# A change to a kernel

A Trainium2 kernel in Tile for eight cores. Each change is traced through the code before it is run; then its result is given, and at the end why.

## The inputs

From the reference program:

~~~python
kernel_name = 'mk_vit_tower_d1_tok_img1024_r4_126472'
~~~

The reference program's inputs, by name, type and shape, before any split over the cores:

~~~text
x: bfloat16 [16, 4, 128, 256]
L0_tok_w1: bfloat16 [32, 128]
L0_tok_b1: bfloat16 [32]
L0_tok_w2: bfloat16 [512, 32]
L0_tok_b2: bfloat16 [512]
L0_attn_Wq: bfloat16 [256, 256]
L0_attn_Wk: bfloat16 [256, 256]
L0_attn_Wv: bfloat16 [256, 256]
L0_attn_Wo: bfloat16 [256, 256]
L0_attn_rel_emb: bfloat16 [32, 16]
L0_ffn_Wg: bfloat16 [256, 8]
L0_ffn_bg: bfloat16 [8]
L0_ffn_W1: bfloat16 [8, 256, 1024]
L0_ffn_b1: bfloat16 [8, 1024]
L0_ffn_W2: bfloat16 [8, 1024, 256]
L0_ffn_b2: bfloat16 [8, 256]
~~~

## The kernel

This version passes the check below.

~~~python
import numpy as np
import ml_dtypes
import concourse.bass as bass
import concourse.tile as tile
from concourse import mybir
from concourse.libnrt import PhysicalAddress
from concourse.replica_groups import get_dma_mask_from_physical, logical_to_physical_core_id
BF = mybir.dt.bfloat16
F32 = mybir.dt.float32
ALU = mybir.AluOpType
ACT = mybir.ActivationFunctionType
AX = mybir.AxisListType
NB, G, C, D = 2, 4, 128, 256
NE, HID = 8, 1024
NS = 512
EPS_LN = 1e-5
EPS_MOE = 1e-12
def input_shard_spec():
    return {"x": (("core_a", "core_b", "hbm"), None, None, None)}
def _buckets():
    rel = np.arange(-127, 128)
    nb = 16
    out = (rel > 0).astype(np.int32) * nb
    a = np.abs(rel)
    rp = np.maximum(a, 1).astype(np.float32)
    large = 8 + (np.log(rp / np.float32(8)) / np.float32(np.log(128 / 8)) * np.float32(8)).astype(np.float32)
    large = np.minimum(np.floor(large + np.float32(1e-5)).astype(np.int32), nb - 1)
    return out + np.where(a < 8, a, large)
def _consts_a():
    ident = np.eye(128)
    oh = np.zeros((128, 256))
    oh[_buckets(), np.arange(255)] = 1.0
    return np.concatenate([ident, oh], 1).astype(ml_dtypes.bfloat16)
def _consts_b():
    p = np.arange(128)
    anti = np.eye(128)[::-1]
    tri = (p[:, None] < p[None, :]).astype(np.float64)
    iota = np.broadcast_to(np.arange(512)[None, :] - 256, (128, 512)).astype(np.float64)
    iota8 = np.broadcast_to(np.arange(8)[None, :], (128, 8)).astype(np.float64)
    ones = np.ones((128, 128))
    krow = np.where(p % 32 == 16, -1.0, 0.0)[:, None] * np.ones((1, 2))
    return np.concatenate([anti, tri, iota, ones, krow, iota8], 1).astype(ml_dtypes.bfloat16)
def kernel(tc, ins, outs):
    nc = tc.nc
    out = outs[0]
    cda = nc.inline_tensor(_consts_a(), name="kconsts_a")
    cdb = nc.inline_tensor(_consts_b(), name="kconsts_b")
    import contextlib
    with contextlib.ExitStack() as es:
        sb = es.enter_context(tc.sbuf_pool(name="sb", bufs=1))
        wk = es.enter_context(tc.sbuf_pool(name="wk", bufs=2))
        pacc = es.enter_context(tc.psum_pool(name="pacc", bufs=1))
        pp = es.enter_context(tc.psum_pool(name="pp", bufs=2))
        def ps(shape, dt=F32):
            return pp.tile(shape, dt, name="ps", tag="ps", bufs=2)
        def pq(shape, dt=F32):
            return pp.tile(shape, dt, name="pq", tag="pq", bufs=4)
        def warm(n):
            junk = pq([128, 512])
            for _ in range(n):
                nc.tensor.matmul(junk[:], lhsT=ident, rhs=xs[:, 0, 0:2, :].rearrange("p g d -> p (g d)"), start=True, stop=True, skip_group_check=True)
        xs = sb.tile([128, NB, G, D], BF, name="xs")
        csta = sb.tile([128, 384], BF, name="csta")
        cstb = sb.tile([128, 906], BF, name="cstb")
        w1r = sb.tile([32, 128], BF, name="w1r")
        w2r = sb.tile([128, 128], BF, name="w2r")
        b1c = sb.tile([32, 1], BF, name="b1c")
        b2g = sb.tile([128, 4], BF, name="b2g")
        rel = sb.tile([32, 16], BF, name="rel")
        wr = [sb.tile([128, 2, 256], BF, name=f"wr{i}") for i in range(4)]
        Hk = sb.tile([128, 16, 128], BF, name="Hk")
        W1 = [sb.tile([128, 2, HID], BF, name=f"W1_{e}") for e in range(NE)]
        W2 = [sb.tile([128, 8, D], BF, name=f"W2_{e}") for e in range(NE)]
        wg = sb.tile([128, 2, NE], BF, name="wg")
        bgb = sb.tile([128, NE], BF, name="bgb")
        fb1 = sb.tile([128, HID], BF, name="fb1")
        nc.vector.memset(fb1[:], 0.0)
        fb2 = sb.tile([8, D], BF, name="fb2")
        x = ins["x"]
        nc.sync.dma_start(out=csta[:], in_=cda[:, :])
        nc.gpsimd.dma_start(out=rel[:], in_=ins["L0_attn_rel_emb"][:, :])
        nc.scalar.dma_start(out=w1r[:], in_=ins["L0_tok_w1"][:, :])
        nc.sync.dma_start(out=xs[:].rearrange("c b g d -> c (b g) d"), in_=x[:, :, :, :].rearrange("b g c d -> c (b g) d"))
        nc.gpsimd.dma_start(out=w2r[:], in_=ins["L0_tok_w2"][:, :].rearrange("(c g) h -> c (g h)", g=4))
        nc.gpsimd.dma_start(out=b1c[:], in_=ins["L0_tok_b1"][:].unsqueeze(1))
        nc.gpsimd.dma_start(out=b2g[:], in_=ins["L0_tok_b2"][:].rearrange("(c g) -> c g", g=4))
        for i, n in enumerate(["Wq", "Wk", "Wv", "Wo"]):
            nc.sync.dma_start(out=wr[i][:], in_=ins["L0_attn_" + n][:, :].rearrange("(c p) d -> p c d", p=128))
        nc.sync.dma_start(out=cstb[:], in_=cdb[:, :])
        nc.sync.dma_start(out=wg[:], in_=ins["L0_ffn_Wg"][:, :].rearrange("(k p) e -> p k e", p=128))
        nc.sync.dma_start(out=bgb[:], in_=ins["L0_ffn_bg"][:].partition_broadcast(128))
        nc.sync.dma_start(out=fb1[0:8, :], in_=ins["L0_ffn_b1"][:, :])
        nc.sync.dma_start(out=fb2[:], in_=ins["L0_ffn_b2"][:, :])
        for e in range(NE):
            nc.sync.dma_start(out=W1[e][:], in_=ins["L0_ffn_W1"][e, :, :].rearrange("(k p) h -> p k h", p=128))
            nc.sync.dma_start(out=W2[e][:], in_=ins["L0_ffn_W2"][e, :, :].rearrange("(c p) d -> p c d", p=128))
        ident = csta[:, 0:128]
        oneh = csta[:, 128:384]
        anti = cstb[:, 0:128]
        tri = cstb[:, 128:256]
        iota = cstb[:, 256:768]
        onesb = cstb[:, 768:896]
        krow = cstb[:, 896:897]
        iota8 = cstb[:, 898:906]
        qkpad = [sb.tile([128, 2, 16, 32], BF, name=f"qkpad{i}") for i in range(2)]
        nc.gpsimd.memset(qkpad[0][:], 0.0)
        nc.gpsimd.memset(qkpad[1][:], 0.0)
        vaug = [sb.tile([128, 16, 17], BF, name=f"vaug{b}") for b in range(NB)]
        mpad = [sb.tile([128, 4, 128], BF, name=f"mpad{b}") for b in range(NB)]
        for b in range(NB):
            nc.gpsimd.memset(vaug[b][:], 1.0)
            nc.gpsimd.memset(mpad[b][:], 0.0)
        onef = sb.tile([128, 1], F32, name="onef")
        nc.vector.memset(onef[:], 1.0)
        ind8 = sb.tile([128, NE, 256], BF, name="ind8")
        nc.gpsimd.tensor_copy(ind8[:], ident[:, 0:8].unsqueeze(2).to_broadcast([128, NE, 256]))
        mhalf = sb.tile([128, 1], F32, name="mhalf")
        nc.vector.memset(mhalf[:], -0.5)
        ETY = mybir.EngineType
        es.enter_context(tc.manual_schedule(engines={ETY.PE, ETY.Activation, ETY.DVE, ETY.Pool}))
        hbs = [None] * 4
        tpws = [None] * 4
        def hankel(i, lo=0, hi=32):
            if lo == 0:
                hbs[i] = pq([128, 32, 16])
            for kk in range(lo, hi):
                k0 = 32 * i + kk
                nc.tensor.matmul(hbs[i][:, kk, :], lhsT=oneh[0:32, k0:k0 + 128], rhs=rel[:], start=(kk == 0), stop=True, skip_group_check=True)
        def hk_evac(i):
            nc.scalar.copy(Hk[:, :, 32 * i:32 * i + 32], hbs[i][:].rearrange("p k h -> p h k"))
        w1t = sb.tile([128, 32], BF, name="w1t")
        w2t = sb.tile([32, 4, 128], BF, name="w2t")
        wT = [qkpad[0], qkpad[1], sb.tile([128, 2, 256], BF, name="wTv"), sb.tile([128, 2, 256], BF, name="wTo")]
        def weight_t(i):
            tpw = (pq if i < 2 else ps)([128, 2, 256], BF)
            for dk in range(2):
                for ec in range(2):
                    nc.tensor.transpose(tpw[:, dk, ec * 128:(ec + 1) * 128], wr[i][:, ec, dk * 128:(dk + 1) * 128], ident)
            tpws[i] = tpw
        def wt_evac(i):
            tpw = tpws[i]
            if i < 2:
                dst = qkpad[i][:, :, :, 0:16]
                src = tpw[:].rearrange("p k (h c) -> p k h c", c=16)
                if i == 0:
                    nc.scalar.mul(dst, src, 0.25)
                else:
                    nc.scalar.copy(dst, src)
            else:
                nc.scalar.copy(wT[i][:], tpw[:])
        tp = ps([128, 32], BF)
        nc.tensor.transpose(tp[:], w1r[:], ident[:32, :32])
        nc.vector.tensor_copy(w1t[:], tp[:])
        hankel(0)
        hk_evac(0)
        hankel(1)
        hk_evac(1)
        aps = ps([128, NB, 32])
        for b in range(NB):
            for g in range(G):
                for dj in range(2):
                    nc.tensor.matmul(aps[:, b, :], lhsT=xs[:, b, g, dj * 128:(dj + 1) * 128], rhs=w1t[:],
                                     start=(g == 0 and dj == 0), stop=(g == G - 1 and dj == 1))
        asb = sb.tile([128, NB, 32], F32, name="asb")
        nc.vector.tensor_copy(asb[:], aps[:])
        weight_t(0)
        wt_evac(0)
        hps = ps([32, NB])
        for b in range(NB):
            nc.tensor.matmul(hps[:, b:b + 1], lhsT=asb[:, b, :], rhs=onef[:], start=True, stop=True)
        tp = ps([32, 4, 128], BF)
        for g in range(4):
            nc.tensor.transpose(tp[:, g, :], w2r[:, g * 32:(g + 1) * 32], ident)
        weight_t(1)
        hankel(2, 0, 8)
        pre = sb.tile([32, NB], F32, name="pre")
        nc.vector.tensor_scalar(pre[:], hps[:], 1.0 / D, b1c[:], ALU.mult, ALU.add)
        sq = sb.tile([32, NB], F32, name="sq")
        nc.vector.scalar_tensor_tensor(sq[:], pre[:], 0.044715, pre[:], ALU.mult, ALU.mult)
        nc.vector.scalar_tensor_tensor(sq[:], sq[:], 1.0, pre[:], ALU.add, ALU.mult)
        nc.vector.tensor_scalar(w2t[:], tp[:], 0.5, 0.0, ALU.mult, ALU.add)
        th = sb.tile([32, NB], F32, name="th")
        nc.scalar.activation(th[:], sq[:], ACT.Tanh, scale=0.7978845608028654)
        wt_evac(1)
        hh = sb.tile([32, NB], BF, name="hh")
        nc.vector.scalar_tensor_tensor(hh[:], th[:], 1.0, pre[:], ALU.add, ALU.mult)
        lps = ps([128, NB, G])
        for g in range(G):
            nc.tensor.matmul(lps[:, :, g], lhsT=w2t[:, g, :], rhs=hh[:], start=True, stop=True)
        hankel(2, 8, 32)
        lg = sb.tile([128, NB, G], F32, name="lg")
        nc.vector.tensor_tensor(lg[:], lps[:], b2g[:].unsqueeze(1).to_broadcast([128, NB, G]), ALU.add)
        mx = sb.tile([128, NB], F32, name="mx")
        nc.vector.tensor_reduce(mx[:], lg[:], AX.X, ALU.max, negate=True)
        ex = sb.tile([128, NB, G], F32, name="ex")
        sm = sb.tile([128, NB], F32, name="sm")
        for b in range(NB):
            nc.scalar.activation(ex[:, b, :], lg[:, b, :], ACT.Exp, bias=mx[:, b:b + 1], accum_out=sm[:, b:b + 1])
        rsm = sb.tile([128, NB], F32, name="rsm")
        hk_evac(2)
        hankel(3)
        hk_evac(3)
        diag = sb.tile([128, NB, G, 128], BF, name="diag")
        acc = [pacc.tile([128, D], F32, name=f"acc{b}")[:] for b in range(NB)]
        wts = sb.tile([128, NB, G], F32, name="wts")
        def gate(b, g, two):
            if two:
                nc.vector.tensor_scalar(diag[:, b, g, :], ident, ex[:, b, g:g + 1], rsm[:, b:b + 1], ALU.mult, ALU.mult)
            else:
                nc.vector.tensor_scalar(diag[:, b, g, :], ident, wts[:, b, g:g + 1], 0.0, ALU.mult, ALU.add)
            nc.tensor.matmul(acc[b], lhsT=diag[:, b, g, :], rhs=xs[:, b, g, :], start=(g == 0), stop=False,
                             skip_group_check=True)
        def gate_w(b):
            nc.vector.tensor_scalar(wts[:, b, :], ex[:, b, :], rsm[:, b:b + 1], 0.0, ALU.mult, ALU.add)
        nc.vector.reciprocal(rsm[:, 0:1], sm[:, 0:1])
        gate(0, 0, True)
        gate_w(0)
        gate(0, 1, True)
        nc.vector.reciprocal(rsm[:, 1:2], sm[:, 1:2])
        gate(0, 2, False)
        gate_w(1)
        gate(0, 3, False)
        for g in range(G):
            gate(1, g, False)
        weight_t(2)
        weight_t(3)
        wt_evac(2)
        wt_evac(3)
        sts = {}
        def bn(b, n):
            st = sb.tile([128, 6], F32, name=f"st{n}{b}")
            nc.vector.bn_stats(st[:], acc[b])
            sts[b, n] = st
        mvs, rss = {}, {}
        def aggregate(b, n):
            mv = sb.tile([128, 2], F32, name=f"mv{n}{b}")
            nc.vector.bn_aggr(mv[:], sts[b, n][:])
            mvs[b, n] = mv
        def rstd(b, n):
            rs = sb.tile([128, 1], F32, name=f"rs{n}{b}")
            nc.vector.tensor_scalar(rs[:], mvs[b, n][:, 1:2], EPS_LN, 0.0, ALU.add, ALU.add)
            nc.gpsimd.tensor_tensor(rs[:], rs[:], mhalf[:], ALU.pow)
            rss[b, n] = rs
        def normalize(b, n, dst):
            nc.vector.tensor_scalar(dst, acc[b], mvs[b, n][:, 0:1], rss[b, n][:], ALU.subtract, ALU.mult)
        hn2 = sb.tile([128, NB, D], BF, name="hn2")
        h2T = sb.tile([128, 2, NB, 128], BF, name="h2T")
        def both(shape, name, dt=BF):
            return [sb.tile(shape, dt, name=f"{name}{b}") for b in range(NB)]
        hn = both([128, D], "hn")
        hnT = both([128, 2, 128], "hnT")
        Qs = both([128, 4, 128], "Qs")
        Ks = both([128, 4, 128], "Ks")
        Ms = both([128, 4, 128], "Ms")
        P = both([128, 4, 4, 128], "P")
        rc = both([128, 16], "rc", F32)
        ctx = both([128, 16, 16], "ctx")
        ctxT = both([128, 2, 128], "ctxT")
        def transpose_h(b):
            tpx = ps([128, 2, 128], BF)
            for k in range(2):
                nc.tensor.transpose(tpx[:, k, :], hn[b][:, k * 128:(k + 1) * 128], ident)
            (nc.scalar.copy if b else nc.vector.tensor_copy)(hnT[b][:], tpx[:])
        def project(b):
            kps = ps([128, 4, 128])
            qps = ps([128, 4, 128])
            for dst, w in ((kps, wT[1]), (qps, wT[0])):
                for j in range(4):
                    for k in range(2):
                        nc.tensor.matmul(dst[:, j, :], lhsT=w[:, k, 4 * j:4 * j + 4, :].rearrange("p h c -> p (h c)"),
                                         rhs=hnT[b][:, k, :], start=(k == 0), stop=(k == 1))
            nc.scalar.activation(Ks[b][:], kps[:], ACT.Identity, bias=krow)
            (nc.scalar.copy if b else nc.vector.tensor_copy)(Qs[b][:], qps[:])
        def values(b):
            vps = (pq if b else ps)([128, 16, 16])
            for k in range(2):
                nc.tensor.matmul(vps[:].rearrange("p h c -> p (h c)"), lhsT=hnT[b][:, k, :], rhs=wT[2][:, k, :], start=(k == 0), stop=(k == 1))
            (nc.vector.tensor_copy if b else nc.scalar.copy)(vaug[b][:, :, 0:16], vps[:])
        def bias_in(S, half, n):
            nc.tensor.matmul(S[n][:], lhsT=anti, rhs=Hk[:, 2 * half + n:16:4, :], start=True, stop=False, skip_group_check=True)
        def scores_a(half):
            S = [pq([128, 4, 128]) for _ in range(2)]
            for n in range(2):
                bias_in(S, half, n)
            return S
        def scores_b(b, half, S):
            for j in range(4):
                for n in range(len(S)):
                    i = 2 * half + n
                    r = slice(32 * i, 32 * i + 32)
                    nc.tensor.matmul(S[n][:, j, :], lhsT=Qs[b][r, j, :], rhs=Ks[b][r, j, :], start=False, stop=True, skip_group_check=True)
            for n in range(len(S)):
                i = 2 * half + n
                nc.vector.tensor_reduce(mpad[b][:, :, 32 * i + 16], S[n][:], AX.X, ALU.max)
        def maxes(b):
            mps = (pq if b else ps)([128, 4, 128])
            if b == 0:
                nc.tensor.matmul(mps[:], lhsT=ident, rhs=Qs[b][:], start=True, stop=False, skip_group_check=True)
            for j in range(4):
                nc.tensor.matmul(mps[:, j, :], lhsT=mpad[b][:, j, :], rhs=ident, start=(b == 1 and j == 0), stop=True, skip_group_check=True)
            if b == 0:
                nc.scalar.copy(Ms[b][:], mps[:])
            else:
                nc.vector.tensor_tensor(Ms[b][:], mps[:], Qs[b][:], ALU.add)
        def probs_a(half, pool):
            T = [pool([128, 4, 128]) for _ in range(2)]
            for n in range(2):
                i = 2 * half + n
                for j in range(4):
                    nc.tensor.matmul(T[n][:, j, :], lhsT=Hk[:, 4 * j + i, :], rhs=anti, start=(j == 0), stop=False, skip_group_check=True)
            return T
        def probs_b(b, half, T):
            for j in range(4):
                for n in range(2):
                    i = 2 * half + n
                    r = slice(32 * i, 32 * i + 32)
                    nc.tensor.matmul(T[n][:, j, :], lhsT=Ks[b][r, j, :], rhs=Ms[b][r, j, :], start=False, stop=True, skip_group_check=True)
            for n in range(2):
                nc.scalar.activation(P[b][:, 2 * half + n, :, :], T[n][:], ACT.Exp)
        cxs = [None] * NB
        def context(b):
            cx = pq([128, 16, 17])
            for i in range(4):
                for j in range(4):
                    h = 4 * j + i
                    nc.tensor.matmul(cx[:, h, :], lhsT=P[b][:, i, j, :], rhs=vaug[b][:, h, :], start=(i == 0 and j == 0), stop=True, skip_group_check=True)
            cxs[b] = cx
        def context_n(b):
            cx = cxs[b]
            nc.vector.reciprocal(rc[b][:], cx[:, :, 16])
            nc.vector.tensor_tensor(ctx[b][:], cx[:, :, 0:16], rc[b][:].unsqueeze(2).to_broadcast([128, 16, 16]), ALU.mult)
        def context_t(b):
            ctxf = ctx[b][:].rearrange("p h c -> p (h c)")
            tpc = pq([128, 2, 128], BF)
            for k in range(2):
                nc.tensor.transpose(tpc[:, k, :], ctxf[:, k * 128:(k + 1) * 128], ident)
            nc.scalar.copy(ctxT[b][:], tpc[:])
        def project_out(b):
            for k in range(2):
                nc.tensor.matmul(acc[b], lhsT=ctxT[b][:, k, :], rhs=wT[3][:, k, :], start=False, stop=False, skip_group_check=True)
        hc = both([128, D], "hc")
        def transpose_h2(b):
            src = hc[b][:]
            tpx = ps([128, 2, 128], BF)
            for k in range(2):
                nc.tensor.transpose(tpx[:, k, :], src[:, k * 128:(k + 1) * 128], ident)
            nc.scalar.copy(h2T[:, :, b, :], tpx[:])
        bn(0, 1)
        aggregate(0, 1)
        rstd(0, 1)
        bn(1, 1)
        aggregate(1, 1)
        normalize(0, 1, hn[0][:])
        rstd(1, 1)
        A = [pq([128, 4, 128]) for _ in range(2)]
        bias_in(A, 0, 0)
        transpose_h(0)
        bias_in(A, 0, 1)
        normalize(1, 1, hn[1][:])
        project(0)
        B = scores_a(1)
        transpose_h(1)
        scores_b(0, 0, A + B)
        project(1)
        A = scores_a(0)
        scores_b(1, 0, A)
        values(0)
        B = scores_a(1)
        maxes(0)
        scores_b(1, 1, B)
        A = probs_a(0, ps)
        probs_b(0, 0, A)
        B = probs_a(1, pq)
        maxes(1)
        probs_b(0, 1, B)
        values(1)
        A = probs_a(0, ps)
        probs_b(1, 0, A)
        B = probs_a(1, pq)
        probs_b(1, 1, B)
        context(0)
        context_n(0)
        warm(1)
        context(1)
        warm(1)
        context_t(0)
        context_n(1)
        project_out(0)
        warm(1)
        bn(0, 2)
        context_t(1)
        project_out(1)
        aggregate(0, 2)
        nm0 = sb.tile([128, 1], F32, name="nm0")
        nc.vector.tensor_scalar(nm0[:], mvs[0, 2][:, 0:1], -1.0, 0.0, ALU.mult, ALU.add)
        nc.scalar.activation(hc[0][:], acc[0], ACT.Identity, bias=nm0[:])
        rstd(0, 2)
        bn(1, 2)
        aggregate(1, 2)
        nc.vector.tensor_scalar(hc[1][:], acc[1], mvs[1, 2][:, 0:1], 0.0, ALU.subtract, ALU.add)
        rstd(1, 2)
        warm(2)
        transpose_h2(0)
        b2t = sb.tile([128, 2, NE], F32, name="b2t")
        tpb = ps([128, 2, NE], BF)
        for dj in range(2):
            nc.tensor.transpose(tpb[:, dj, :], fb2[:, dj * 128:(dj + 1) * 128], ident[:8, :8])
        warm(1)
        gl = sb.tile([128, NB, NE], F32, name="gl")
        top = sb.tile([128, NB, 8], F32, name="top")
        idx = sb.tile([128, NB, 8], mybir.dt.uint32, name="idx")
        eq = sb.tile([128, NB, 2, NE], BF, name="eq")
        lt = sb.tile([128, NB, 2, NE], BF, name="lt")
        i8 = iota8.unsqueeze(1).to_broadcast([128, 2, NE])
        gpss = [None] * NB
        def router(b):
            gpss[b] = ps([128, NE])
            for k in range(2):
                nc.tensor.matmul(gpss[b][:], lhsT=h2T[:, k, b, :], rhs=wg[:, k, :], start=(k == 0), stop=(k == 1))
        def logits(b):
            nc.vector.scalar_tensor_tensor(gl[:, b, :], gpss[b][:], rss[b, 2][:], bgb[:], ALU.mult, ALU.add)
        def top8(b):
            nc.vector.max(top[:, b, :], gl[:, b, :])
        def top_idx(b):
            nc.vector.max_index(idx[:, b, :], top[:, b, :], gl[:, b, :])
        def choices(b, dst, op):
            ib = idx[:, b, 0:2].unsqueeze(2).to_broadcast([128, 2, NE])
            nc.vector.tensor_tensor(dst[:, b, :, :], i8, ib, op)
        rps = {}
        def ranks(b):
            if b == 0:
                rps[0] = pq([128, NB, NE])
                rps[1] = pq([1, 2, NE])
            pps, cps = rps[0], rps[1]
            for bb in range(NB):
                mm = [(onesb, lt[:, b, r, :]) for r in range(2)]
                if bb == b:
                    mm += [(tri, eq[:, b, r, :]) for r in range(2)]
                elif bb > b:
                    mm += [(onesb, eq[:, b, r, :]) for r in range(2)]
                for n, (l, r_) in enumerate(mm):
                    nc.tensor.matmul(pps[:, bb, :], lhsT=l, rhs=r_, start=(b == 0 and bb == 0 and n == 0), stop=(b == 1 and n == len(mm) - 1), skip_group_check=True)
            for v, src in enumerate((eq, lt)):
                for r in range(2):
                    nc.tensor.matmul(cps[:, v, :], lhsT=onesb[:, 0:1], rhs=src[:, b, r, :], start=(b == 0 and v == 0 and r == 0), stop=(b == 1 and r == 1), skip_group_check=True)
        router(0)
        nc.scalar.copy(b2t[:], tpb[:])
        transpose_h2(1)
        warm(1)
        router(1)
        logits(0)
        top8(0)
        logits(1)
        top_idx(0)
        top8(1)
        choices(0, eq, ALU.is_equal)
        top_idx(1)
        choices(0, lt, ALU.is_gt)
        choices(1, eq, ALU.is_equal)
        choices(1, lt, ALU.is_gt)
        for b in range(NB):
            nc.scalar.activation(hn2[:, b, :], hc[b][:], ACT.Copy, scale=rss[b, 2][:])
        warm(2)
        ranks(0)
        ranks(1)
        pps, cps = rps[0], rps[1]
        ge = sb.tile([128, NB, NE], F32, name="ge")
        nc.vector.tensor_tensor(ge[:], top[:], top[:, :, 0:1].to_broadcast([128, NB, NE]), ALU.subtract)
        nc.scalar.activation(ge[:], ge[:], ACT.Exp)
        gpre = sb.tile([128, 1], F32, name="gpre")
        nc.scalar.activation(gpre[:], ge[:, 0, 0:1], ACT.Gelu)
        warm(2)
        sall = sb.tile([128, NB], F32, name="sall")
        ssel = sb.tile([128, NB], F32, name="ssel")
        pm = sb.tile([128, NB, 2, NE], F32, name="pm")
        for b in range(NB):
            nc.vector.scalar_tensor_tensor(pm[:, b, :, :], pps[:, b, :].unsqueeze(1).to_broadcast([128, 2, NE]), -256.0, eq[:, b, :, :], ALU.add, ALU.mult)
        pos = sb.tile([128, NB, 2], F32, name="pos")
        nc.vector.tensor_reduce(pos[:], pm[:], AX.X, ALU.add)
        E = sb.tile([128, NB, 2, NS], BF, name="E")
        for hf in range(2):
            cs = slice(256 * hf, 256 * hf + 256)
            for b in range(NB):
                for r in range(2):
                    nc.vector.tensor_scalar(E[:, b, r, cs], iota[:, cs], pos[:, b, r:r + 1], 0.0, ALU.is_equal, ALU.add)
        cnt = sb.tile([1, 2, NE], mybir.dt.int32, name="cnt")
        nc.vector.tensor_scalar(cnt[:, 0, :], cps[:, 0, :], 1.0, 0.0, ALU.max, ALU.add)
        nc.vector.tensor_copy(cnt[:, 1, :], cps[:, 1, :])
        nc.vector.tensor_reduce(sall[:], ge[:], AX.X, ALU.add)
        nc.vector.tensor_reduce(ssel[:], ge[:, :, 0:2], AX.X, ALU.add)
        nc.vector.scalar_tensor_tensor(ssel[:], sall[:], EPS_MOE, ssel[:], ALU.mult, ALU.max)
        nc.vector.reciprocal(ssel[:], ssel[:])
        gt = sb.tile([128, NB, 2], F32, name="gt")
        nc.vector.tensor_tensor(gt[:], ge[:, :, 0:2], ssel[:].unsqueeze(2).to_broadcast([128, NB, 2]), ALU.mult)
        hts = [None] * NE
        why = "counts and offsets of 512 choices"
        def loads(eng, v, e0, e1, lo, hi):
            _, vals = nc.values_load_multi_w_load_instructions(
                cnt[:, v, e0:e1], engines=[eng], min_val=lo, max_val=hi, skip_runtime_bounds_check_because=why)
            return list(vals)
        xgs = [None] * NE
        offs = [0] * NE
        pregs = [nc.tensor.shape_register(e) for e in range(NE)]
        aregs = [nc.scalar.shape_register(e) for e in range(NE)]
        vregs = [nc.vector.shape_register(e) for e in range(NE)]
        def shapes(eng, ety, regs, two):
            for e0 in (0, 4):
                v = loads(ety, 0, e0, e0 + 4, 1, 256)
                eng.move_shape(regs[e0:e0 + 4], [((1, n), (256, 2)) if two else ((1, n),) for n in v])
        shapes(nc.scalar, ETY.Activation, aregs, True)
        offs[1:8] = loads(ETY.DVE, 1, 1, 8, 0, NS)
        xsrt = sb.tile([128, 2, NS + 256], BF, name="xsrt")
        nc.gpsimd.memset(xsrt[:, :, NS:], 0.0)
        ysrt = sb.tile([128, 2, NS + 256], BF, name="ysrt")
        yts = [sb.tile([128, 2, 256], BF, name=f"yt{i}") for i in range(2)]
        for yt in yts:
            nc.gpsimd.memset(yt[:], 0.0)
        for hf in range(2):
            xp = ps([128, 2, 256])
            cs = slice(256 * hf, 256 * hf + 256)
            for k in range(2):
                for n in range(4):
                    nc.tensor.matmul(xp[:, k, :], lhsT=hn2[:, n // 2, k * 128:(k + 1) * 128], rhs=E[:, n // 2, n % 2, cs], start=(n == 0), stop=(n == 3))
            nc.scalar.copy(xsrt[:, 0, cs], xp[:, 0, :])
            nc.vector.tensor_copy(xsrt[:, 1, cs], xp[:, 1, :])
            if hf == 0:
                shapes(nc.vector, ETY.DVE, vregs, False)
                dg = sb.tile([128, NB, 2, 128], BF, name="dg")
                for b in range(NB):
                    for r in range(2):
                        nc.vector.tensor_scalar(dg[:, b, r, :], ident, gt[:, b, r:r + 1], 0.0, ALU.mult, ALU.add)
        def prep(e):
            if e == 0:
                xgs[e] = xsrt[:, :, 0:256]
            else:
                xg = wk.tile([128, 2, 256], BF, name="xg", bufs=4)
                nc.vector.tensor_copy(xg[:], xsrt[:, :, bass.ds(offs[e], 256)])
                xgs[e] = xg[:]
        def up(e):
            ht = wk.tile([128, 8, 256], BF, name="ht", bufs=2)
            for c2 in range(4):
                hp = pq([128, 2, 256])
                for cc in range(2):
                    c = 2 * c2 + cc
                    o = hp[:, cc, :].shape_from_register(pregs[e])
                    nc.tensor.matmul(o, lhsT=fb1[:, c * 128:(c + 1) * 128], rhs=ind8[:, e, :].shape_from_register(pregs[e]), start=True, stop=False)
                    for k in range(2):
                        nc.tensor.matmul(o, lhsT=W1[e][:, k, c * 128:(c + 1) * 128], rhs=xgs[e][:, k, :].shape_from_register(pregs[e]), start=False, stop=(k == 1))
                nc.scalar.activation(ht[:, 2 * c2:2 * c2 + 2, :].shape_from_register(aregs[e]), hp[:].shape_from_register(aregs[e]), ACT.Gelu)
            hts[e] = ht
        def down(e):
            yp = ps([128, 2, 256])
            for dj in range(2):
                for c in range(8):
                    nc.tensor.matmul(yp[:, dj, :].shape_from_register(pregs[e]), lhsT=W2[e][:, c, dj * 128:(dj + 1) * 128],
                                     rhs=hts[e][:, c, :].shape_from_register(pregs[e]), start=(c == 0), stop=(c == 7))
            yt = yts[e % 2]
            for dj in range(2):
                nc.vector.tensor_scalar(yt[:, dj, :].shape_from_register(vregs[e]), yp[:, dj, :].shape_from_register(vregs[e]), b2t[:, dj, e:e + 1], 0.0, ALU.add, ALU.add)
            if e == 0:
                nc.vector.tensor_copy(ysrt[:, :, 0:256], yt[:])
            else:
                nc.vector.tensor_copy(ysrt[:, :, bass.ds(offs[e], 256)], yt[:])
        GT = sb.tile([128, NB, 4, 128], BF, name="GT")
        def gates():
            for b in range(NB):
                gp = ps([128, 4, 128])
                for t in range(4):
                    for r in range(2):
                        nc.tensor.matmul(gp[:, t, :], lhsT=E[:, b, r, t * 128:(t + 1) * 128], rhs=dg[:, b, r, :], start=(r == 0), stop=(r == 1))
                nc.scalar.copy(GT[:, b, :, :], gp[:])
        if True:
            shapes(nc.tensor, ETY.PE, pregs, False)
            prep(0)
            prep(1)
            prep(2)
            up(0)
            for e in range(NE):
                if e + 3 < NE:
                    prep(e + 3)
                if e + 1 < NE:
                    up(e + 1)
                if e == 1:
                    gates()
                down(e)
        ys = []
        for t in range(4):
            tp = pq([128, D], BF)
            for dj in range(2):
                nc.tensor.transpose(tp[:, dj * 128:(dj + 1) * 128], ysrt[:, dj, t * 128:(t + 1) * 128], ident)
            y = sb.tile([128, D], BF, name=f"y{t}")
            if t % 2 == 0:
                nc.vector.tensor_copy(y[:], tp[:])
            else:
                nc.scalar.copy(y[:], tp[:])
            ys.append(y)
        for b in range(NB):
            for t in range(4):
                nc.tensor.matmul(acc[b], lhsT=GT[:, b, t, :], rhs=ys[t][:], start=False, stop=(t == 3), skip_group_check=True)
        mine = [sb.tile([128, D], BF, name=f"mine{b}") for b in range(NB)]
        every = [sb.tile([128, 8, D], BF, name=f"every{b}") for b in range(NB)]
        nc.vector.tensor_copy(mine[0][:], acc[0])
        nc.scalar.copy(mine[1][:], acc[1])
        ov = out[:, :, :].rearrange("(r b) p d -> b p r d", b=NB)
        with tc.collective(replica_groups=[list(range(8))], shared_outs=[ev[:] for ev in every], sems=2 * NB) as cc:
            for arm in tc.SwitchCoreId([ETY.Pool, ETY.SP, ETY.Activation], n=512):
                rank = arm.logical % 8
                root = PhysicalAddress.from_phys(logical_to_physical_core_id(arm.logical - rank, arm.node_id_4), node_id=arm.node_id_4)
                if rank:
                    mask = get_dma_mask_from_physical(arm.pa.phys, root.phys)
                    for b in range(NB):
                        cc.remote_dma(every[b][:, rank, :], mine[b][:], remote_sem=cc.sems[2 * b + rank // 4],
                                      pid=root.pnc, routing_id=root.rid, dma_engine_mask=mask)
                else:
                    cc.wait_entry_barrier(synchronizes=[ev[:] for ev in every])
                    engs = [nc.sync, nc.scalar]
                    for b in range(NB):
                        engs[b].dma_start(out=ov[b, :, 0, :], in_=mine[b][:])
                    for b in range(NB):
                        for k in range(2):
                            grp = range(4 * k + (k == 0), 4 * k + 4)
                            inc = 0
                            for r in grp:
                                peer = logical_to_physical_core_id(arm.logical + r, arm.node_id_4)
                                inc += get_dma_mask_from_physical(peer, arm.pa.phys).bit_count()
                            cc.wait_inc(cc.sems[2 * b + k], inc, acquire=[every[b][:, grp[0]:grp[-1] + 1, :]])
                    for b in range(NB):
                        for k in range(2):
                            grp = range(4 * k + (k == 0), 4 * k + 4)
                            engs[k].dma_start(out=ov[b, :, grp[0]:grp[-1] + 1, :], in_=every[b][:, grp[0]:grp[-1] + 1, :])
~~~

## The check

Each version is built for the chip and then run in the instruction-level simulator with its race detector on. The run must end, and the outputs must be finite and agree with the reference within bounds. A version can fail by a data race, a semaphore race, a deadlock, NaN or inf, wrong values, a read of memory that it has not written, or a refusal by the build. The simulator fills memory that was never written with NaN and refuses most reads of bytes that still belong to an earlier tile. Tile gives a tile its slot at its first write; tiles of one tag take their slots in the order in which the code first writes them, while other ready work may be reordered; a deadlock over slots is found when the kernel is built. The race detector takes semaphore waits and drains, with what follows from them, as order. Queue order serves between TensorE's matmuls and transposes, except in the row-tile case below; on another engine it does not order a compute instruction's write after an earlier compute instruction's read, whatever the distance. It also counts as data races, when nothing orders them, two engines on one PSUM bank and 32-partition quadrant, reads included; two matmuls from different row tiles of one tiling mode into one bank and quadrant; and two Pool instructions in which different Q7 cores both read or both write the same 16 partitions, the cores being counted from each operand's start partition. A wait on an engine's compute instruction covers its earlier compute instructions. Most reads of SBUF or PSUM bytes last written under another tensor's name are refused, padding included.

## Change 1, to the kernel above

~~~diff
--- before.py
+++ after.py
@@ -105,10 +105,10 @@
         qkpad = [sb.tile([128, 2, 16, 32], BF, name=f"qkpad{i}") for i in range(2)]
         nc.gpsimd.memset(qkpad[0][:], 0.0)
         nc.gpsimd.memset(qkpad[1][:], 0.0)
-        vaug = [sb.tile([128, 16, 17], BF, name=f"vaug{b}") for b in range(NB)]
+        vaug = sb.tile([128, NB, 16, 17], BF, name="vaug")
+        nc.gpsimd.memset(vaug[:], 1.0)
         mpad = [sb.tile([128, 4, 128], BF, name=f"mpad{b}") for b in range(NB)]
         for b in range(NB):
-            nc.gpsimd.memset(vaug[b][:], 1.0)
             nc.gpsimd.memset(mpad[b][:], 0.0)
         onef = sb.tile([128, 1], F32, name="onef")
         nc.vector.memset(onef[:], 1.0)
@@ -212,26 +212,11 @@
                              skip_group_check=True)
         def gate_w(b):
             nc.vector.tensor_scalar(wts[:, b, :], ex[:, b, :], rsm[:, b:b + 1], 0.0, ALU.mult, ALU.add)
-        nc.vector.reciprocal(rsm[:, 0:1], sm[:, 0:1])
-        gate(0, 0, True)
-        gate_w(0)
-        gate(0, 1, True)
-        nc.vector.reciprocal(rsm[:, 1:2], sm[:, 1:2])
-        gate(0, 2, False)
-        gate_w(1)
-        gate(0, 3, False)
-        for g in range(G):
-            gate(1, g, False)
-        weight_t(2)
-        weight_t(3)
-        wt_evac(2)
-        wt_evac(3)
-        sts = {}
+        sts, mvs, rss = {}, {}, {}
         def bn(b, n):
             st = sb.tile([128, 6], F32, name=f"st{n}{b}")
             nc.vector.bn_stats(st[:], acc[b])
             sts[b, n] = st
-        mvs, rss = {}, {}
         def aggregate(b, n):
             mv = sb.tile([128, 2], F32, name=f"mv{n}{b}")
             nc.vector.bn_aggr(mv[:], sts[b, n][:])
@@ -241,6 +226,22 @@
             nc.vector.tensor_scalar(rs[:], mvs[b, n][:, 1:2], EPS_LN, 0.0, ALU.add, ALU.add)
             nc.gpsimd.tensor_tensor(rs[:], rs[:], mhalf[:], ALU.pow)
             rss[b, n] = rs
+        nc.vector.reciprocal(rsm[:, 0:1], sm[:, 0:1])
+        for g in range(G):
+            gate(0, g, True)
+        nc.vector.reciprocal(rsm[:, 1:2], sm[:, 1:2])
+        gate_w(1)
+        gate(1, 0, False)
+        bn(0, 1)
+        gate(1, 1, False)
+        aggregate(0, 1)
+        gate(1, 2, False)
+        rstd(0, 1)
+        gate(1, 3, False)
+        weight_t(2)
+        weight_t(3)
+        wt_evac(2)
+        wt_evac(3)
         def normalize(b, n, dst):
             nc.vector.tensor_scalar(dst, acc[b], mvs[b, n][:, 0:1], rss[b, n][:], ALU.subtract, ALU.mult)
         hn2 = sb.tile([128, NB, D], BF, name="hn2")
@@ -271,11 +272,12 @@
                                          rhs=hnT[b][:, k, :], start=(k == 0), stop=(k == 1))
             nc.scalar.activation(Ks[b][:], kps[:], ACT.Identity, bias=krow)
             (nc.scalar.copy if b else nc.vector.tensor_copy)(Qs[b][:], qps[:])
-        def values(b):
-            vps = (pq if b else ps)([128, 16, 16])
-            for k in range(2):
-                nc.tensor.matmul(vps[:].rearrange("p h c -> p (h c)"), lhsT=hnT[b][:, k, :], rhs=wT[2][:, k, :], start=(k == 0), stop=(k == 1))
-            (nc.vector.tensor_copy if b else nc.scalar.copy)(vaug[b][:, :, 0:16], vps[:])
+        def values():
+            vps = pq([128, NB, 16, 16])
+            for b in range(NB):
+                for k in range(2):
+                    nc.tensor.matmul(vps[:, b, :, :].rearrange("p h c -> p (h c)"), lhsT=hnT[b][:, k, :], rhs=wT[2][:, k, :], start=(k == 0), stop=(k == 1))
+            nc.vector.tensor_copy(vaug[:, :, :, 0:16], vps[:])
         def bias_in(S, half, n):
             nc.tensor.matmul(S[n][:], lhsT=anti, rhs=Hk[:, 2 * half + n:16:4, :], start=True, stop=False, skip_group_check=True)
         def scores_a(half):
@@ -323,7 +325,7 @@
             for i in range(4):
                 for j in range(4):
                     h = 4 * j + i
-                    nc.tensor.matmul(cx[:, h, :], lhsT=P[b][:, i, j, :], rhs=vaug[b][:, h, :], start=(i == 0 and j == 0), stop=True, skip_group_check=True)
+                    nc.tensor.matmul(cx[:, h, :], lhsT=P[b][:, i, j, :], rhs=vaug[:, b, h, :], start=(i == 0 and j == 0), stop=True, skip_group_check=True)
             cxs[b] = cx
         def context_n(b):
             cx = cxs[b]
@@ -345,12 +347,9 @@
             for k in range(2):
                 nc.tensor.transpose(tpx[:, k, :], src[:, k * 128:(k + 1) * 128], ident)
             nc.scalar.copy(h2T[:, :, b, :], tpx[:])
-        bn(0, 1)
-        aggregate(0, 1)
-        rstd(0, 1)
+        normalize(0, 1, hn[0][:])
         bn(1, 1)
         aggregate(1, 1)
-        normalize(0, 1, hn[0][:])
         rstd(1, 1)
         A = [pq([128, 4, 128]) for _ in range(2)]
         bias_in(A, 0, 0)
@@ -364,17 +363,16 @@
         project(1)
         A = scores_a(0)
         scores_b(1, 0, A)
-        values(0)
         B = scores_a(1)
+        scores_b(1, 1, B)
         maxes(0)
-        scores_b(1, 1, B)
         A = probs_a(0, ps)
         probs_b(0, 0, A)
         B = probs_a(1, pq)
         maxes(1)
         probs_b(0, 1, B)
-        values(1)
         A = probs_a(0, ps)
+        values()
         probs_b(1, 0, A)
         B = probs_a(1, pq)
         probs_b(1, 1, B)
@@ -385,10 +383,10 @@
         warm(1)
         context_t(0)
         context_n(1)
+        warm(1)
+        context_t(1)
         project_out(0)
-        warm(1)
         bn(0, 2)
-        context_t(1)
         project_out(1)
         aggregate(0, 2)
         nm0 = sb.tile([128, 1], F32, name="nm0")
@@ -448,20 +446,17 @@
         transpose_h2(1)
         warm(1)
         router(1)
-        logits(0)
-        top8(0)
-        logits(1)
-        top_idx(0)
-        top8(1)
-        choices(0, eq, ALU.is_equal)
-        top_idx(1)
-        choices(0, lt, ALU.is_gt)
-        choices(1, eq, ALU.is_equal)
-        choices(1, lt, ALU.is_gt)
+        warm(1)
+        ranks(0)
+        warm(2)
+        for b in range(NB):
+            logits(b)
+            top8(b)
+            top_idx(b)
+            choices(b, eq, ALU.is_equal)
+            choices(b, lt, ALU.is_gt)
         for b in range(NB):
             nc.scalar.activation(hn2[:, b, :], hc[b][:], ACT.Copy, scale=rss[b, 2][:])
-        warm(2)
-        ranks(0)
         ranks(1)
         pps, cps = rps[0], rps[1]
         ge = sb.tile([128, NB, NE], F32, name="ge")
@@ -469,7 +464,7 @@
         nc.scalar.activation(ge[:], ge[:], ACT.Exp)
         gpre = sb.tile([128, 1], F32, name="gpre")
         nc.scalar.activation(gpre[:], ge[:, 0, 0:1], ACT.Gelu)
-        warm(2)
+        warm(3)
         sall = sb.tile([128, NB], F32, name="sall")
         ssel = sb.tile([128, NB], F32, name="ssel")
         pm = sb.tile([128, NB, 2, NE], F32, name="pm")
~~~

### Trace

1. The hunks, in the diff's order.
 - `vaug`: two tiles `[128,16,17]` become one `[128,2,16,17]`, with one Pool memset.
 - Gate block: moved below `bn`, `aggregate` and `rstd`. Batch 0 now uses `gate(0, g, True)` for all four g, and `bn(0,1)`, `aggregate(0,1)`, `rstd(0,1)` sit between the batch 1 gates. Touches `diag`, `wts`, `acc[0]`, `acc[1]`.
 - `values()`: one `pq` tile `[128,2,16,16]` for both batches, one DVE copy.
 - `context`: reads `vaug[:, b, h, :]`.
 - LN1: `normalize(0,1,...)` moves ahead of `bn(1,1)`.
 - Attention: `scores_b(1,1,B)` before `maxes(0)`; `values()` after the second `probs_a(0, ps)`.
 - Output: `context_t(1)` before `project_out(0)`; one `warm` moved.
 - Router: `ranks(0)` moves ahead of the loop of `logits`, `top8`, `top_idx`, `choices`; that loop becomes per batch; `warm` calls shift.
 - `warm(2)` becomes `warm(3)` after `gpre`.

2. `vaug`. Is every byte written before `context`? `memset(vaug[:], 1.0)` covers all 2·16·17 elements per partition. `nc.vector.tensor_copy(vaug[:, :, :, 0:16], vps[:])` then overwrites columns 0..15, leaving column 16 at 1.0. In the destination the b step is 272 and the h step 17, both within the partition. The source is PSUM, read by VectorE, which is legal. Both `context` calls come later in program order, so Tile adds the wait on the copy. No fault here.

3. Gates. With `two` true, `diag = ident * ex * rsm`. For b=0 this reads `rsm[:, 0:1]`, written by the reciprocal just above. Batch 0 no longer needs `wts[:, 0, :]`, and its removed `gate_w(0)` leaves no reader, since only `gate(1, g, False)` reads `wts`, at b=1, after `gate_w(1)`. The values stay the softmax weights.

4. Does `bn(0,1)` collide with a matmul? `bn` reads `acc[0]`, while the PE is writing `acc[1]`. Each `pacc` tile is `[128,256]` F32, 1 KiB, padded to its own 2 KiB bank, so the banks differ. `bn(0,1)` depends on `gate(0,3)`, which is earlier. `rstd` uses `mhalf`, set before `manual_schedule`. `normalize(0,1,...)` reads `mvs[0,1]` and `rss[0,1]`, both filled by then.

5. `values()` in PSUM: 2·256 fp32 is 2048 bytes, exactly one bank. Order: b=0 k=0 (start), b=0 k=1, b=1 k=0 (start), b=1 k=1. The second start clears the has_written bits of the whole bank on those quadrants, but not the data (the Trainium skill, PSUM page). The b=0 columns are already complete, and b=1 k=1 adds to bits set by b=1 k=0. Sound.

6. Slots of `pq` (4) and `ps` (2) in attention. `scores_a(0)` and `scores_a(1)` for batch 1 take four `pq`, each released by a `tensor_reduce` in `scores_b`. `maxes(0)` takes one `ps`; `probs_a(0, ps)` takes two, the second waiting for the ACT copy into `Ms[0]`, which depends only on the earlier max matmuls. Then `probs_a(1,pq)` takes two `pq`, `maxes(1)` one, `values()` one: four in all. The last `probs_a(1, pq)` waits until two of these four are released, by the Exps of `probs_b(0,1)` on ACT or the DVE reads in `maxes(1)` and `values()`, all issued earlier. Nothing in the chain waits on a later instruction. No cycle.

7. Output part. `pq` order: cx0, junk, cx1, junk, tpc0, junk, tpc1. The tpc0 tile can use cx0's slot after `context_n(0)`, which is earlier on DVE. `context_t(1)` needs `ctx[1]` from `context_n(1)`, also earlier. `project_out(0)` after it needs `ctxT[0]` only. `bn(0,2)` follows `project_out(0)`. Fine.

8. Router: who writes `eq` and `lt` before `ranks(0)`? The new text is `router(1)`, `warm(1)`, `ranks(0)`, `warm(2)`, then `for b in range(NB): logits(b) ... choices(b, eq, ALU.is_equal); choices(b, lt, ALU.is_gt)`.
 Run `ranks(0)` by hand. `rps[0]` and `rps[1]` are made. At bb=0, `mm` begins `(onesb, lt[:, 0, 0, :])`, `(onesb, lt[:, 0, 1, :])`, then `(tri, eq[:, 0, 0, :])`, `(tri, eq[:, 0, 1, :])`. At bb=1 it reads the same `lt` and `eq` slices with `onesb`. The `cps` loop reads `eq[:, 0, r, :]` and `lt[:, 0, r, :]` again.
 `eq` and `lt` are declared with `sb.tile(...)` without a memset. Their only writer is `nc.vector.tensor_tensor(dst[:, b, :, :], i8, ib, op)` in `choices`, whose first call is now below.

9. Could Tile move the write ahead of the read? Dependencies follow the order of tracing: the matmul's read is traced first, so `choices(0, eq, ...)` becomes a write after that read, ordered behind it. PE is also held to written order by `manual_schedule`. The functions run their instructions when called, so no deferral by closure either. The first matmul of `ranks(0)` therefore reads `lt` at a point where nothing has written it, on every schedule. Since a tile gets its slot only at its first write, `lt` at that read has neither data nor a slot of its own.

10. Which form does this take? Either the tracing or the simulator refuses the read of an unwritten tile, or NaN from unwritten SBUF flows into `pps`. The read itself comes before any NaN in a result. A slot deadlock is conceivable if the reader waits for an allocation that its own dependant makes; the printed lines do not decide how the builder words it.

11. Remaining places. The per-batch loop keeps `logits`, `top8`, `top_idx`, `choices` in producer order. `ranks(1)` runs after all `choices` and its flags are unchanged. `rps` tiles are held across `warm`, leaving two `pq` slots for junk tiles, which have no readers and free on completion. `gpss[0]` and `gpss[1]` hold the two `ps` slots until `logits`; nothing between needs a `ps` tile. `warm(3)` only adds a matmul into a junk tile.

12. Weighing. The attention, gate and `vaug` edits close. The move of `ranks(0)` above `choices(0, ...)` is certain on every schedule: `lt[:, 0, 0, :]` is read before its first write. The forecast is a read of memory never written; NaN on the way, or a refusal or stall at the build over the unplaced tile, are less likely namings of the same fault.

Verdict before the run: it reads memory that it has not written, or goes out of bounds (chance of passing: 2 in 100).

### Result

The version read memory that it had not written, or went out of bounds.

~~~text
concourse.bass_interp.WorkerFailure: Worker process crashed during simulation: 1 (exit code 1), 2 (exit code 1), 3 (exit code 1), 4 (exit code 1), 5 (exit code 1), 6 (exit code 1), 7 (exit code 1), 8 (exit code 1)
Worker 1 raised RuntimeError: Attempt to read data for sbuf tensor lt_763 (id: 103) accessed memory that's uninitialized
(The other workers' errors are in this exception's `raised`, and on stderr.)
~~~

## Trying a fix

Step 8 found this fault: worker 1's uninitialized `lt_763` is the `lt` tile, which `ranks(0)`, moved above `choices`, reads first. The repair has to write batch 0's `eq` and `lt` before `ranks(0)`; placing that call after the loop leaves every other moved line alone.

~~~diff
--- before.py
+++ after.py
@@ -448,5 +448,4 @@
         router(1)
         warm(1)
-        ranks(0)
         warm(2)
         for b in range(NB):
@@ -456,4 +455,5 @@
             choices(b, eq, ALU.is_equal)
             choices(b, lt, ALU.is_gt)
+        ranks(0)
         for b in range(NB):
             nc.scalar.activation(hn2[:, b, :], hc[b][:], ACT.Copy, scale=rss[b, 2][:])
~~~

Both `choices` calls of each batch now precede every `ranks` call, so the matmuls read written bytes and wait for VectorE. `ranks(0)` still opens the accumulation in `pps` and `cps` before `ranks(1)` closes it. The two `pq` tiles are now taken after `warm(2)`, which needs no more slots than before. The remaining risk is a fault in the attention or gate edits that the early read hid; the slot order there closes. Chance of passing: 92 in 100.

The patched version passed the check.

The pass confirms that `eq` and `lt` are written before `ranks(0)` reads them, and that no second fault was hidden. It proves no other hunk alone, and the patched version was not run on a chip. The patch cures the fault. It gives up only the early place of `ranks(0)`, which could not hold. Directly above `ranks(1)`, after the `hn2` activations, would serve as well.

## Why change 1 failed

The rule is that a matmul's read of a tile that this core's own instructions fill needs an earlier write in the code, because dependencies follow the order in which accesses are traced. It comes from the check and the message. In the passing kernel both `choices(0, ...)` calls stood above `ranks(0)`. A chip would be harmed too: by the code the matmuls would count whatever bytes lay there into `pps` and `cps`, giving wrong positions, counts and offsets (not run).

The trace in hindsight. Steps 8 and 9 decided it and hold: the first found the read above its only writer, the second closed the escape of a reordering. The result settles the doubt left in step 10: the build went through, and the simulator refused the read itself, before any NaN in a result and without a slot deadlock. The closures of `vaug`, the gates, `values()` and the attention order are borne out together as far as the patched version shows, since it leaves those edits as they were; no run tested one of them alone.

To carry over. When a call is moved earlier to fill an engine's idle time, list each slice of a tile that it reads, find the calls that first write those bytes, and check that they still stand above it. The tile's first writer alone is not enough: `choices(0, ...)` writes `lt` first, but `ranks(1)` reads the slices that `choices(1, ...)` writes.
